# A change to a kernel

A Trainium2 kernel in raw Bass. Each change is traced through the code before it is run; then its result is given, and at the end why.

## The inputs

From the reference program:

~~~python
kernel_name = 'mk_gnn_preln_d2_gnn_r8_b7bef5'
~~~

The reference program's inputs, by name, type and shape:

~~~text
x: float32 [12500, 32]
src: int32 [200000]
dst: int32 [200000]
edge_attr_16: float32 [200000, 16]
L0_gnn_w1a: float32 [48, 96]
L0_gnn_b1a: float32 [96]
L0_gnn_w1b: float32 [96, 96]
L0_gnn_b1b: float32 [96]
L0_gnn_w2a: float32 [128, 48]
L0_gnn_b2a: float32 [48]
L0_gnn_w2b: float32 [48, 32]
L0_gnn_b2b: float32 [32]
~~~

## The kernel

This version passes the check below. Parts that the changes do not touch are left out, as marked.

~~~python
from contextlib import ExitStack
import concourse.bass as bass
from concourse import mybir
FP32 = mybir.dt.float32
BF16 = mybir.dt.bfloat16
FP16 = mybir.dt.float16
FP8 = mybir.dt.float8e3
U8 = mybir.dt.uint8
I32 = mybir.dt.int32
ALU = mybir.AluOpType
ACT = mybir.ActivationFunctionType
AX = mybir.AxisListType
P = 128
N = 12500
E = 200000
DN = 32
DE = 16
DI = DN + DE
DH = 2 * DI
STEPS = 10
ALPHA = 0.1
EPS = 1e-5
J = -(-N // P)
NP = P * J
NL = N - P * (J - 1)
G = 16
T = 1568
# ... lines 28 to 31 left out
ROUND = 12582912.0
ZB = 7
ZJ = J // ZB
ZW = ZJ * DN
SLOTS = 2
WD = 4
WBITS = 2
WINDOWS = NP // WD
WG = P // WD
WC = WD * J
TD = T + SLOTS * G
assert P == 1 << BITS and WD == 1 << WBITS and T == J * G and WC <= 512 and T % G == 0 and NP > N and EP >= E and J % ZB == 0 and ZW <= 512
def per_node(tile, d=DN):
    return tile.rearrange("p (j d) -> p j d", d=d)
def spread_over(column, d=DN):
    return column.unsqueeze(2).broadcast_to([P, J, d])
def row_vector(v):
    return v.rearrange("(a d) -> a d", a=1)
class Dram:
    def __init__(self, nc):
        dram = lambda name, shape, dt=FP32: nc.dram_tensor(name, shape, dt).ap()
        self.table = dram("row_table", (NP, DN))
        self.attrs = dram("attrs_padded", (EP, DE))
        self.keys = dram("edge_keys", (EP, 2))
        self.starts = dram("window_starts", (1, WINDOWS), I32)
        self.running = dram("running_sums", (P, TD, DH))
        self.counts = dram("edge_counts", (J + SLOTS, P, J, P), U8)
class Kept:
    def __init__(self, nc, ctx, dram, tag):
        self.tag, self.dram = tag, dram
        sb = lambda name, shape, dt=FP32: ctx.enter_context(nc.sbuf_tensor(f"{name}_{tag}", shape, dt))
        self.banks = ctx.enter_context(nc.psum_tensor(f"banks_{tag}", [P, 8, 512], FP32))
# ... lines 64 to 66 left out
        self.in_deg = sb("in_deg", [P, J])
        self.in_cap = sb("in_cap", [P, J])
        self.in_inv = sb("in_inv", [P, J])
        self.src_norm = sb("src_norm", [P, J])
        self.dst_norm = sb("dst_norm", [P, J])
        self.iota = sb("iota_row", [P, P])
        self.iota16 = sb("iota_row16", [P, P], BF16)
        self.ident = sb("identity", [P, P])
        self.zeros = sb("zeros", [P, 512])
        self.zeros16 = sb("zeros16", [P, P], BF16)
        self.w1a = sb("w1a_b1a", [P, DH])
# ... lines 78 to 82 left out
class Edges:
    def __init__(self, nc, ctx, tag):
        sb = lambda name, shape, dt=FP32: ctx.enter_context(nc.sbuf_tensor(f"{name}_{tag}", shape, dt))
        self.src = sb("src_ends", [P, T], I32)
        self.dst = sb("dst_ends", [P, T], I32)
        self.src_part = sb("src_part", [P, T])
        self.src_place = sb("src_place", [P, T])
        self.dst_part = sb("dst_part", [P, T])
        self.dst_place = sb("dst_place", [P, T])
def setup(nc, b, edges, ins):
    with ExitStack() as ctx:
        sem = lambda name: ctx.enter_context(nc.semaphore(f"{name}_{b.tag}"))
        sb = lambda name, shape, dt=FP32: ctx.enter_context(nc.sbuf_tensor(f"{name}_{b.tag}", shape, dt))
        filled, loaded, attrs_copied, iotas, ident_made, split = (
            sem("filled"), sem("loaded"), sem("attrs_copied"), sem("iotas"), sem("ident_made"), sem("split"))
        zero_rows = sb("zero_rows", [P, (EP - E) * DE // 64])
        iota_i = sb("iota_int", [P, P], I32)
        low, high = sb("end_low", [P, T], I32), sb("end_high", [P, T], I32)
        block = ctx.enter_context(nc.Block())
# ... lines 102 to 111 left out
            for tile, ends in ((edges.src, ins["src"]), (edges.dst, ins["dst"])):
# ... lines 113 to 127 left out
        def _(pool):
            nc.gpsimd.iota(iota_i[:, :], pattern=[[1, P]], base=0, channel_multiplier=0).then_inc(iotas, 1)
            nc.gpsimd.memset(b.ident[:, :], 0.0).then_inc(ident_made, 1)
            pool.wait_ge(ident_made, 1)
            nc.gpsimd.affine_select(out=b.ident[:, :], in_=b.ident[:, :], compare_op=ALU.not_equal, fill=1.0,
                                    base=0, pattern=[[-1, P]], channel_multiplier=1).then_inc(ident_made, 1)
            pool.wait_ge(ident_made, 2)
# ... lines 135 to 176 left out
        block = ctx.enter_context(nc.Block())
# ... lines 178 to 199 left out
        def _(act):
            act.wait_ge(done, 6)
            nc.scalar.sqrt(mean[:, :], var[:, :]).then_inc(rooted, 1)
def store_table(nc, b, tile):
    tag = b.tag
    with nc.semaphore(f"table_stored_{tag}") as stored, nc.Block() as block:
        @block.sync
        def _(sp):
            sp.dma_start(b.dram.table.rearrange("(p j) d -> p (j d)", j=J), tile[:, :]).then_inc(stored, 16)
            sp.wait_ge(stored, 16)
def degrees(nc, b, edges):
    with ExitStack() as ctx:
        sem = lambda name: ctx.enter_context(nc.semaphore(f"{name}_{b.tag}"))
        sb = lambda name, shape, dt=FP32: ctx.enter_context(nc.sbuf_tensor(f"{name}_{b.tag}", shape, dt))
        hot, used, summed, normed = sem("hot_made"), sem("hot_used"), sem("deg_summed"), sem("deg_normed")
        rooted = sem("deg_rooted")
        term, out_cap = sb("deg_newton", [P, J]), sb("out_cap", [P, J])
        part_hot = sb("part_hot", [P, 2, 2, G // 2, P], BF16)
        place_hot = sb("place_hot", [P, 2, 2, G // 2, J], BF16)
        count = b.banks
        block = ctx.enter_context(nc.Block())
# ... lines 221 to 243 left out
        def _(act):
            act.wait_ge(normed, 3)
            nc.scalar.sqrt(b.src_norm[:, :], out_cap[:, :]).then_inc(rooted, 1)
            nc.scalar.sqrt(b.dst_norm[:, :], b.in_cap[:, :]).then_inc(rooted, 1)
# ... lines 248 to 263 left out
def edge_sums(nc, b, edges, agg_tile, messages, s, tiles, third=None):
    idx, rows, turn, msg, part_hot, spread, w_third = tiles
    sums, work = b.banks, b.banks[:, ZB, :]
    sums_to = per_node(agg_tile[:, :], DH + 1) if messages else per_node(b.f[:, :])
    with nc.Block() as block:
# ... lines 269 to 272 left out
                pool.sem_inc(s["taken"], 1)
# ... lines 274 to 279 left out
            pool.inc_swdge_sem([s["gathered"]], [T * 16], mode="sub")
        if messages:
            @block.sync
            def _(sp):
                attrs = b.dram.attrs.rearrange("(p t) d -> p t d", t=T)
                with sp.Fori(0, T // G) as i:
                    sp.wait_ge(s["idx_ready"], i + 1)
                    sp.sem_inc(s["taken"], 1)
                    sp.dma_start(rows[:, :, DN:DI], attrs[:, bass.ds(i * G, G), :]).then_inc(s["attrs"], 16)
                    sp.wait_ge(s["attrs"], (i + 1) * 16)
                    sp.sem_inc(s["attrs_ready"], 1)
            @block.scalar
            def _(act):
                with act.Fori(0, T // G) as i:
                    for c in range(0, G, 2):
                        act.wait_ge(s["turned"], i * (G // 2) + c // 2 + 1)
                        nc.scalar.copy(turn[:, :], work[:, 0:P]).then_inc(s["turn_read"], 1)
# ... lines 297 to 302 left out
                nc.vector.tensor_copy(w_third[:, :], b.w1a[:, bass.ds(third * DN, DN)]).then_inc(s["ones"], 1)
# ... lines 304 to 312 left out
                        nc.vector.tensor_scalar(msg[:, r, :], work[:, 256:256 + DN], 0.0, None, ALU.max).then_inc(s["mix_read"], 1)
# ... lines 314 to 326 left out
                nc.vector.tensor_copy(to, sums[:, z, 0:ZW].rearrange("p (j d) -> p j d", d=DN)).then_inc(s["copied"], 1)
            dve.wait_ge(s["copied"], ZB)
        @block.tensor
        def _(pe):
# ... lines 331 to 335 left out
            pe.sem_inc(s["mix_read"], 1)
# ... lines 337 to 356 left out
            for z in range(ZB):
                last = zero(z, start=False, stop=True)
            last.then_inc(s["summed"], 1)
def node_mlp(nc, b, agg_tile):
    B = 2
    with ExitStack() as ctx:
        tag = b.tag
        sem = lambda name: ctx.enter_context(nc.semaphore(f"mlp_{name}_{tag}"))
        staged, turned, turn_read, agg_mixed, agg_read, hidden, hidden_read, out_made, out_added, filled = (
# ... lines 366 to 368 left out
        h_in = ctx.enter_context(nc.sbuf_tensor(f"h_in_{tag}", [P, B, DN], FP32))
# ... lines 370 to 372 left out
        mid = ctx.enter_context(nc.sbuf_tensor(f"mid_{tag}", [P, B * P], FP32))
        block = ctx.enter_context(nc.Block())
        ps = b.banks
        agg = per_node(agg_tile[:, :], DH + 1)
        h = per_node(b.h[:, :])
        @block.vector
        def _(dve):
# ... lines 380 to 384 left out
            with dve.Fori(0, J // B) as i:
                at = bass.ds(i * B, B)
# ... lines 387 to 398 left out
        def _(act):
            act.wait_ge(filled, 2)
            with act.Fori(0, J // B) as i:
                act.wait_ge(agg_mixed, i + 1)
                nc.scalar.copy(mix[:, :], ps[0:DH, 1, 0:B * P]).then_inc(agg_read, 1)
                act.wait_ge(hidden, i + 1)
                nc.scalar.activation(mid[0:DI, :], ps[0:DI, 2, 0:B * P], ACT.Relu, bias=b.b2a[:, :]).then_inc(hidden_read, 1)
        @block.tensor
        def _(pe):
            with pe.Fori(0, J // B) as i:
                pe.wait_ge(staged, 2 * i + 2)
                for c in range(B):
                    nc.tensor.transpose(ps[0:DH + 1, 0, c * P:(c + 1) * P], agg_in[:, c, :], b.ident[:, :])
                    last = nc.tensor.transpose(ps[0:DN, 4, c * P:(c + 1) * P], h_in[:, c, :], b.ident[:, :])
                last.then_inc(turned, 1)
                pe.wait_ge(turn_read, 2 * i + 2)
                nc.tensor.matmul(ps[0:DH, 1, 0:B * P], b.w1b[:, :], agg_t[:, :], start=True, stop=True).then_inc(agg_mixed, 1)
                pe.wait_ge(agg_read, i + 1)
                nc.tensor.matmul(ps[0:DI, 2, 0:B * P], b.w2a_h[:, :], h_t[:, :], start=True, stop=False)
                nc.tensor.matmul(ps[0:DI, 2, 0:B * P], b.w2a_agg[:, :], mix[:, :], start=False, stop=True).then_inc(hidden, 1)
                pe.wait_ge(hidden_read, i + 1)
                for c in range(B):
                    last = nc.tensor.matmul(ps[:, 3, c * DN:(c + 1) * DN], mid[0:65, c * P:(c + 1) * P], b.w2b[0:65, :],
                                            start=True, stop=True)
                last.then_inc(out_made, 1)
                pe.wait_ge(out_added, i + 1)
GATHER_SEMS = ("idx_ready", "taken", "rows_ready", "attrs", "attrs_ready", "turned", "turn_read", "ones", "mixed", "mix_read", "used", "hot",
               "summed", "copied", "scaled", "stored")
def general_layers(nc, b, edges, agg_tile):
    with ExitStack() as ctx:
        s = {name: ctx.enter_context(nc.semaphore(f"any_{name}")) for name in GATHER_SEMS}
        low, high = s["idx_ready"].num, s["stored"].num
        assert high - low == len(GATHER_SEMS) - 1
        s["gathered"] = ctx.enter_context(nc.semaphore("any_gathered"))
        sb = lambda name, shape, dt=FP32: ctx.enter_context(nc.sbuf_tensor(f"any_{name}", shape, dt))
        tiles = (sb("idx", [P, G], I32), sb("rows", [P, G, 64]), sb("turn", [P, P]), sb("msg", [P, 2, DN]),
                 sb("part_hot", [P, 2, P]), sb("spread", [P, 2, J * DN]), sb("w_third", [P, DN]))
        spread = tiles[5]
        def start_again():
            nc.gpsimd.sem_clear(range(low, high + 1))
            nc.all_engine_barrier()
        layer_norm_relu(nc, b, "in")
        store_table(nc, b, b.h)
        with nc.Fori(0, DH // DN) as third:
            edge_sums(nc, b, edges, agg_tile, True, s, tiles, third)
            start_again()
        node_mlp(nc, b, agg_tile)
        layer_norm_relu(nc, b, "mid")
        with nc.Block() as block:
            @block.vector
            def _(dve):
                nc.vector.tensor_copy(b.f[:, :], b.h[:, :]).then_inc(s["scaled"], 1)
                dve.wait_ge(s["scaled"], 1)
        start_again()
        with nc.Fori(0, STEPS) as step:
            with nc.Block() as block:
                @block.vector
                def _(dve):
                    nc.vector.tensor_tensor(per_node(spread[:, 0, :]), per_node(b.f[:, :]), spread_over(b.src_norm[:, :]),
                                            ALU.mult).then_inc(s["scaled"], 1)
                @block.sync
                def _(sp):
                    sp.wait_ge(s["scaled"], 1)
                    sp.dma_start(b.dram.table.rearrange("(p j) d -> p (j d)", j=J), spread[:, 0, :]).then_inc(s["stored"], 16)
                    sp.wait_ge(s["stored"], 16)
            start_again()
            edge_sums(nc, b, edges, agg_tile, False, s, tiles)
            start_again()
            with nc.Block() as block:
                @block.vector
                def _(dve):
                    combine(nc, dve, b, s["scaled"])
            start_again()
def combine(nc, dve, b, scaled):
    nc.vector.tensor_tensor(per_node(b.f[:, :]), per_node(b.f[:, :]), spread_over(b.dst_norm[:, :]), ALU.mult).then_inc(scaled, 1)
    dve.wait_ge(scaled, 1)
    nc.vector.tensor_scalar(b.f[:, :], b.f[:, :], 1.0 - ALPHA, None, ALU.mult).then_inc(scaled, 1)
    dve.wait_ge(scaled, 2)
    nc.vector.scalar_tensor_tensor(out=b.f[:, :], in0=b.h[:, :], scalar=ALPHA, in1=b.f[:, :], op0=ALU.mult,
                                   op1=ALU.add).then_inc(scaled, 1)
    dve.wait_ge(scaled, 3)
def store_result(nc, b, out):
    with nc.semaphore(f"result_added_{b.tag}") as added, nc.semaphore(f"result_stored_{b.tag}") as stored, nc.Block() as block:
        @block.vector
        def _(dve):
            nc.vector.tensor_tensor(b.f[:, :], b.f[:, :], b.x[:, :], ALU.add).then_inc(added, 1)
        @block.sync
        def _(sp):
            sp.wait_ge(added, 1)
# ... lines 488 to 493 stand in the diff
        edges = Edges(nc, ctx, "any")
        agg_tile = ctx.enter_context(nc.sbuf_tensor("agg_nodes_any", [P, J * (DH + 1)], FP32))
        setup(nc, b, edges, ins)
# ... lines 497 to 504 stand in the diff
    import numpy as np
    import concourse.bacc as bacc
    from concourse.bass_utils import run_bass_kernel_spmd
    nc = bacc.Bacc("TRN2", target_bir_lowering=False, num_devices=1)
    arrays, ins = {}, {}
    for name in INPUTS:
        a = np.ascontiguousarray(inputs[name])
        arrays[f"in_{name}"] = a
        ins[name] = nc.dram_tensor(f"in_{name}", a.shape, mybir.dt.from_np(a.dtype), kind="ExternalInput").ap()
    out = nc.dram_tensor("out_nodes", (N, DN), FP32, kind="ExternalOutput").ap()
    program(nc, ins, out)
    result = run_bass_kernel_spmd(nc, [arrays], core_ids=[0])
    return result.results[0]["out_nodes"]
~~~

## The check

Each version is built for the chip and then run in the instruction-level simulator with its race detector on. The run must end, and the outputs must be finite and agree with the reference within bounds. A version can fail by a data race, a semaphore race, a deadlock, NaN or inf, wrong values, a read of memory that it has not written, or a refusal by the build. The simulator fills memory that was never written with NaN and refuses most reads of bytes that still belong to an earlier tile.

## Change 1, to the kernel above

~~~diff
--- before.py
+++ after.py
@@ -488,6 +488,552 @@
             sp.dma_start(out[0:P * (J - 1), :].rearrange("(j p) d -> p j d", p=P), per_node(b.f[:, :])[:, 0:J - 1, :]).then_inc(stored, 16)
             sp.dma_start(out[P * (J - 1):N, :], b.f[0:NL, (J - 1) * DN:J * DN]).then_inc(stored, 16)
             sp.wait_ge(stored, 32)
+def prepare_sorted(nc, b, edges, ins, kept):
+    same, cont, last_row, unsorted = kept
+    with ExitStack() as ctx:
+        sem = lambda name: ctx.enter_context(nc.semaphore(f"{name}_{b.tag}"))
+        sb = lambda name, shape, dt=FP32: ctx.enter_context(nc.sbuf_tensor(f"{name}_{b.tag}", shape, dt))
+        made, keyed, first_in, summed, counted, moved, starts_out, starts_in, tri = (
+            sem("prep_made"), sem("keys_made"), sem("next_first_in"), sem("below_summed"), sem("prep_counted"),
+            sem("keys_stored"), sem("starts_stored"), sem("starts_turned"), sem("triangle_made"))
+        node = sb("dst_number", [P, T])
+        keys = sb("keys", [P, T, 2])
+        window = sb("dst_window", [P, T], I32)
+        inner = sb("dst_in_window", [P, T], I32)
+        window_f, inner_f = sb("dst_window_f", [P, T]), sb("dst_in_window_f", [P, T])
+        next_i, next_f = sb("next_first_int", [P, 1], I32), sb("next_first", [P, 1])
+        below, ones = sb("triangle", [P, P]), sb("ones", [P, P])
+        column, through = sb("column_count", [P, J]), sb("columns_through", [P, J])
+        start, last = sb("node_start", [P, J]), sb("node_last", [P, J])
+        part, turned_starts = sb("last_part", [P, J]), sb("turned_starts", [J, WG], I32)
+        drop = sb("drop_any", [P, T])
+        block = ctx.enter_context(nc.Block())
+        @block.gpsimd
+        def _(pool):
+            nc.gpsimd.memset(ones[:, :], 1.0).then_inc(tri, 1)
+            nc.gpsimd.memset(below[:, :], 1.0).then_inc(tri, 1)
+            pool.wait_ge(tri, 2)
+            nc.gpsimd.affine_select(out=below[:, :], in_=below[:, :], compare_op=ALU.is_gt, fill=0.0, base=0,
+                                    pattern=[[1, P]], channel_multiplier=-1).then_inc(tri, 1)
+        @block.sync
+        def _(sp):
+            sp.wait_ge(made, 1)
+            sp.dma_start(next_i[0:P - 2, :], ins["dst"][T:T * (P - 1)].rearrange("(p t) -> p t", t=T)[:, 0:1],
+                         allow_slow_non_contiguous=True).then_inc(first_in, 16)
+            sp.dma_start(next_i[P - 2:P - 1, :], ins["dst"][T * (P - 1):T * (P - 1) + 1].rearrange("(p t) -> p t", t=1)) \
+                .then_inc(first_in, 16)
+            sp.wait_ge(keyed, 2)
+            sp.dma_start(b.dram.keys.rearrange("(p t) k -> p (t k)", t=T), keys[:, :, :].rearrange("p t k -> p (t k)")) \
+                .then_inc(moved, 16)
+            sp.wait_ge(starts_in, 1)
+            sp.dma_start(b.dram.starts.rearrange("a (j w) -> (a j) w", w=WG), turned_starts[:, :]).then_inc(starts_out, 16)
+            sp.wait_ge(starts_out, 16)
+            sp.wait_ge(moved, 16)
+        @block.vector
+        def _(dve):
+            n = [0]
+            def step(ins_):
+                n[0] += 1
+                ins_.then_inc(made, 1)
+                dve.wait_ge(made, n[0])
+            step(nc.vector.memset(next_i[:, :], NP))
+            step(nc.vector.scalar_tensor_tensor(out=node[:, :], in0=edges.dst_place[:, :], scalar=float(P),
+                                                in1=edges.dst_part[:, :], op0=ALU.mult, op1=ALU.add))
+            step(nc.vector.memset(same[:, :], 0.0))
+            step(nc.vector.tensor_tensor(same[:, 1:T], node[:, 1:T], node[:, 0:T - 1], ALU.is_equal))
+            dve.wait_ge(first_in, 32)
+            step(nc.vector.tensor_copy(next_f[:, :], next_i[:, :]))
+            step(nc.vector.tensor_tensor(cont[:, :], next_f[:, :], node[:, T - 1:T], ALU.is_equal))
+            step(nc.vector.tensor_tensor(drop[:, 1:T], node[:, 1:T], node[:, 0:T - 1], ALU.is_lt))
+            step(nc.vector.tensor_tensor(drop[:, 0:1], next_f[:, :], node[:, T - 1:T], ALU.is_lt))
+            step(nc.vector.memset(unsorted[:, :], 0.0))
+            step(nc.vector.tensor_reduce(unsorted[:, 0:1], drop[:, :], AX.X, ALU.max))
+            step(nc.vector.tensor_scalar(window[:, :], edges.dst[:, :], WBITS, None, ALU.logical_shift_right))
+            step(nc.vector.tensor_scalar(inner[:, :], edges.dst[:, :], WD - 1, None, ALU.bitwise_and))
+            step(nc.vector.tensor_copy(window_f[:, :], window[:, :]))
+            step(nc.vector.tensor_copy(inner_f[:, :], inner[:, :]))
+            nc.vector.tensor_copy(keys[:, :, 0:1], edges.src_part[:, :].unsqueeze(2)).then_inc(keyed, 1)
+            step(nc.vector.scalar_tensor_tensor(out=inner_f[:, :], in0=edges.src_place[:, :], scalar=float(WD),
+                                                in1=inner_f[:, :], op0=ALU.mult, op1=ALU.add))
+            step(nc.vector.scalar_tensor_tensor(out=inner_f[:, :], in0=window_f[:, :], scalar=float(WC),
+                                                in1=inner_f[:, :], op0=ALU.mult, op1=ALU.add))
+            step(nc.vector.tensor_scalar(node[:, :], node[:, :], float(N), float(2 * NP * J), ALU.is_ge, ALU.mult))
+            nc.vector.tensor_tensor(keys[:, :, 1:2], inner_f[:, :].unsqueeze(2), node[:, :].unsqueeze(2), ALU.add).then_inc(keyed, 1)
+            dve.wait_ge(summed, 1)
+            step(nc.vector.tensor_copy(column[:, :], b.banks[:, 1, 0:J]))
+            step(nc.vector.tensor_tensor_scan(through[:, :], column[:, :], b.zeros[:, 0:J], 0.0, ALU.add, ALU.add))
+            step(nc.vector.tensor_tensor(start[:, :], through[:, :], column[:, :], ALU.subtract))
+            step(nc.vector.tensor_tensor(start[:, :], start[:, :], b.banks[:, 0, 0:J], ALU.add))
+            nc.vector.tensor_copy(column[:, :], start[:, :]).then_inc(counted, 1)
+            step(nc.vector.tensor_tensor(last[:, :], start[:, :], b.in_deg[:, :], ALU.add))
+            step(nc.vector.tensor_scalar(last[:, :], last[:, :], -1.0, 0.0, ALU.add, ALU.max))
+            step(nc.vector.tensor_scalar(part[:, :], last[:, :], 1.0 / T, 0.5 / T - 0.5, ALU.mult, ALU.add))
+            step(nc.vector.tensor_scalar(part[:, :], part[:, :], ROUND, None, ALU.add))
+            step(nc.vector.tensor_scalar(part[:, :], part[:, :], ROUND, None, ALU.subtract))
+            step(nc.vector.tensor_scalar(part[:, :], part[:, :], float(TD - T), float(TD - T), ALU.mult, ALU.add))
+            step(nc.vector.tensor_tensor(last_row[:, :], last[:, :], part[:, :], ALU.add))
+            dve.wait_ge(summed, 2)
+            step(nc.vector.tensor_copy(turned_starts[:, :].unsqueeze(2),
+                                       b.banks[0:J, 2, 0:P].rearrange("j (w d) -> j w d", d=WD)[:, :, 0:1]))
+            dve.sem_inc(starts_in, 1)
+            dve.wait_ge(keyed, 2)
+        @block.tensor
+        def _(pe):
+            pe.wait_ge(tri, 3)
+            nc.tensor.matmul(b.banks[:, 0, 0:J], below[:, :], b.in_deg[:, :], start=True, stop=True)
+            nc.tensor.matmul(b.banks[:, 1, 0:J], ones[:, :], b.in_deg[:, :], start=True, stop=True).then_inc(summed, 1)
+            pe.wait_ge(counted, 1)
+            nc.tensor.transpose(b.banks[0:J, 2, 0:P], start[:, :], b.ident[:, :]).then_inc(summed, 1)
+def messages_and_counts(nc, b, edges, same, tail):
+    Q = 4
+    QC, QW = G // Q, WG // Q
+    with ExitStack() as ctx:
+        sem = lambda name: ctx.enter_context(nc.semaphore(f"{name}_{b.tag}"))
+        sb = lambda name, shape, dt=FP32: ctx.enter_context(nc.sbuf_tensor(f"{name}_{b.tag}", shape, dt))
+        gathered = [sem(f"gathered{s}") for s in range(SLOTS)]
+        attrs_in = [sem(f"attrs_in{s}") for s in range(SLOTS)]
+        keys_in = [sem(f"keys_in{s}") for s in range(SLOTS)]
+        sums_out = [sem(f"sums_out{s}") for s in range(SLOTS)]
+        counts_out = [sem(f"counts_out{s}") for s in range(SLOTS)]
+        indexed, taken, passed, turned, turn_read, mixed, mix_read, summed = (
+            sem("indexed"), sem("rows_taken"), sem("passed"), sem("pairs_turned"), sem("pairs_read"), sem("mixed"),
+            sem("mix_read"), sem("run_summed"))
+        hot, counted, count_read, local_made, filled, starts_in, tailed = (
+            sem("window_hot"), sem("window_counted"), sem("counts_read"), sem("keys_local"), sem("loop_filled"),
+            sem("starts_loaded"), sem("tail_kept"))
+        idx = sb("idx", [P, SLOTS, G], I32)
+        rows = sb("rows", [P, SLOTS, G, 64])
+        turn = sb("turn", [P, 2, 2 * P])
+        sums = sb("run_sums", [P, SLOTS, G, DH])
+        starts = sb("starts", [1, WINDOWS], I32)
+        keys = sb("window_keys", [P, SLOTS, WG, 2])
+        local = sb("local_keys", [P, SLOTS, WG])
+        base = sb("window_base", [P, 1])
+        iota_i, iota_w = sb("iota_wide_int", [P, WC], I32), sb("iota_wide", [P, WC], FP16)
+        part_hot = sb("window_src_hot", [P, 2, QW, P], BF16)
+        place_hot = sb("window_place_hot", [P, 2, QW, WC], BF16)
+        stage = sb("count_stage", [P, SLOTS, J, P], U8)
+        block = ctx.enter_context(nc.Block())
+        T_BANK, M_BANK, C_BANK = (0, 1), (2, 3), (4, 6)
+        n_loops = J // SLOTS
+        @block.gpsimd
+        def _(pool):
+            nc.gpsimd.iota(iota_i[:, :], pattern=[[1, WC]], base=0, channel_multiplier=0).then_inc(filled, 1)
+            with pool.Fori(0, n_loops) as i:
+                for s in range(SLOTS):
+                    g = i * SLOTS + s
+                    pool.wait_ge(turned, (g + 1) * Q)
+                    pool.sem_inc(taken, 1)
+                    nc.gpsimd.tensor_copy(idx[:, s, :], edges.src[:, bass.ds(g * G, G)]).then_inc(indexed, 1)
+                    pool.wait_ge(indexed, g + 1)
+                    pool.sem_inc(taken, 1)
+                    for c in range(G):
+                        pool.indirect_dma_start(out=rows[:, s, c, 0:DN], out_offset=None, in_=b.dram.table,
+                                                in_offset=bass.IndirectOffsetOnAxis(ap=idx[:, s, c:c + 1], axis=0)) \
+                            .then_inc(gathered[s], 16)
+        @block.sync
+        def _(sp):
+            sp.dma_start(starts[:, :], b.dram.starts).then_inc(starts_in, 16)
+            sp.wait_ge(starts_in, 16)
+            attrs = b.dram.attrs.rearrange("(p t) d -> p t d", t=T)
+            firsts = [sp.alloc_register(f"window_first{w}") for w in range(8)]
+            sp.wait_ge(filled, 6)
+            def store(s, at):
+                sp.dma_start(b.dram.running[:, bass.ds(at * G, G) if not isinstance(at, int) else slice(at * G, (at + 1) * G), :],
+                             sums[:, s, :, :]).then_inc(sums_out[s], 16)
+                sp.dma_start(b.dram.counts[bass.ds(at, 1)].rearrange("a p j c -> (a p) (j c)"),
+                             stage[:, s, :, :].rearrange("p j c -> p (j c)")).then_inc(counts_out[s], 16)
+            with sp.Fori(0, n_loops) as i:
+                for s in range(SLOTS):
+                    g = i * SLOTS + s
+                    sp.wait_ge(turned, (g + 1) * Q)
+                    sp.sem_inc(passed, 1)
+                    sp.dma_start(rows[:, s, :, DN:DI], attrs[:, bass.ds(g * G, G), :]).then_inc(attrs_in[s], 16)
+                    sp.wait_ge(summed, g * G + G + 1)
+                    sp.wait_ge(count_read, (g + 1) * (WG // 2))
+                    sp.sem_inc(passed, 1)
+                    store(s, g)
+                    sp.wait_ge(hot, (g + 1) * (2 * WG))
+                    sp.sem_inc(passed, 1)
+                    for w in range(0, WG, 8):
+                        for k in range(0, 8, 4):
+                            sp.reg_load(firsts[k:k + 4], starts[0:1, bass.ds(g * WG + (w + k), 4)])
+                        for k in range(8):
+                            first = sp.snap(firsts[k], min_val=0, max_val=E)
+                            sp.dma_start(keys[:, s, w + k, :], b.dram.keys[bass.ds(first, P), :]).then_inc(keys_in[s], 16)
+            for s in range(SLOTS):
+                sp.wait_ge(summed, SLOTS * G + J * G - (SLOTS - 1 - s) * G)
+                sp.wait_ge(count_read, (SLOTS + J - (SLOTS - 1 - s)) * (WG // 2))
+                store(s, J + s)
+            for s in range(SLOTS):
+                sp.wait_ge(sums_out[s], (n_loops + 1) * 16)
+                sp.wait_ge(counts_out[s], (n_loops + 1) * 16)
+        @block.vector
+        def _(dve):
+            nc.vector.memset(rows[:, :, :, DN:64], 0.0).then_inc(filled, 1)
+            nc.vector.memset(sums[:, :, :, :], 0.0).then_inc(filled, 1)
+            nc.vector.memset(stage[:, :, :, :], 0).then_inc(filled, 1)
+            nc.vector.memset(base[:, :], 0.0).then_inc(filled, 1)
+            dve.wait_ge(filled, 5)
+            nc.vector.memset(rows[:, :, :, DI:DI + 1], 1.0).then_inc(filled, 1)
+            nc.vector.tensor_copy(iota_w[:, :], iota_i[:, :]).then_inc(filled, 1)
+            dve.wait_ge(filled, 7)
+            dve.sem_inc(hot, SLOTS * 2 * WG)
+            dve.sem_inc(summed, SLOTS * G)
+            with dve.Fori(0, n_loops) as i:
+                for s in range(SLOTS):
+                    g = i * SLOTS + s
+                    dve.wait_ge(keys_in[s], (i + 1) * (WG * 16))
+                    nc.vector.tensor_scalar(local[:, s, :].unsqueeze(2), keys[:, s, :, 1:2], base[:, :], None,
+                                            ALU.subtract).then_inc(local_made, 1)
+                    dve.wait_ge(local_made, g * 2 + 1)
+                    nc.vector.tensor_scalar(base[:, :], base[:, :], float(WG * WC), None, ALU.add).then_inc(local_made, 1)
+                    for q in range(Q):
+                        dve.wait_ge(counted, g * (WG // 2) + (q + 1) * (QW // 2))
+                        for w in range(QW):
+                            k = q * QW + w
+                            nc.vector.tensor_scalar(part_hot[:, q % 2, w, :], b.iota16[:, :], keys[:, s, k, 0:1], None,
+                                                    ALU.is_equal).then_inc(hot, 1)
+                            nc.vector.tensor_scalar(place_hot[:, q % 2, w, :], iota_w[:, :], float(k * WC), local[:, s, k:k + 1],
+                                                    ALU.add, ALU.is_equal).then_inc(hot, 1)
+                        for c in range(q * QC, (q + 1) * QC):
+                            if c % QC == 0:
+                                dve.wait_ge(mix_read, g * Q + q + 2)
+                            before = sums[:, s, c - 1, :] if c else sums[:, 1 - s, G - 1, :]
+                            dve.wait_ge(summed, SLOTS * G + g * G + c)
+                            nc.vector.scalar_tensor_tensor(out=sums[:, s, c, :], in0=before, scalar=same[:, bass.ds(g * G + c, 1)],
+                                                           in1=sums[:, s, c, :], op0=ALU.mult, op1=ALU.add).then_inc(summed, 1)
+            dve.wait_ge(summed, SLOTS * G + T)
+            nc.vector.tensor_copy(tail[:, :], sums[:, SLOTS - 1, G - 1, :]).then_inc(tailed, 1)
+            dve.wait_ge(tailed, 1)
+        @block.scalar
+        def _(act):
+            act.wait_ge(filled, 7)
+            act.sem_inc(turn_read, 1)
+            act.sem_inc(mix_read, 1)
+            act.sem_inc(count_read, SLOTS * (WG // 2))
+            with act.Fori(0, n_loops) as i:
+                for s in range(SLOTS):
+                    g = i * SLOTS + s
+                    def read_counts(r):
+                        at = C_BANK[r % 2]
+                        act.wait_ge(counted, SLOTS * (QW // 2) + g * (WG // 2) + (r + 1))
+                        to = stage[:, s, :, 2 * r * WD:(2 * r + 2) * WD].bitcast(FP8).rearrange("p j (w d) -> p w j d", d=WD)
+                        of = b.banks[:, at:at + 2, 0:WC].rearrange("p w (j d) -> p w j d", d=WD)
+                        nc.scalar.activation(to, of, ACT.Copy, scale=0.5, saturate=False).then_inc(count_read, 1)
+                    act.wait_ge(counts_out[s], (i + 1) * 16)
+                    act.wait_ge(sums_out[s], (i + 1) * 16)
+                    act.sem_inc(passed, 1)
+                    for q in range(Q):
+                        m = q % 2
+                        act.wait_ge(turned, SLOTS * Q + g * Q + (q + 1))
+                        nc.scalar.copy(turn[:, m, :], b.banks[:, T_BANK[m], 0:2 * P]).then_inc(turn_read, 1)
+                        read_counts(q * (QW // 2))
+                        read_counts(q * (QW // 2) + 1)
+                        act.wait_ge(mixed, g * Q + (q + 1))
+                        nc.scalar.activation(sums[:, s, q * QC:(q + 1) * QC, :],
+                                             b.banks[:, M_BANK[m], 0:QC * DH].rearrange("p (c d) -> p c d", d=DH),
+                                             ACT.Relu).then_inc(mix_read, 1)
+                        read_counts(q * (QW // 2) + 2)
+                        read_counts(q * (QW // 2) + 3)
+        @block.tensor
+        def _(pe):
+            pe.sem_inc(turned, SLOTS * Q)
+            pe.sem_inc(counted, SLOTS * (QW // 2))
+            with pe.Fori(0, n_loops) as i:
+                for s in range(SLOTS):
+                    g = i * SLOTS + s
+                    def count(r):
+                        pe.wait_ge(hot, SLOTS * 2 * WG + g * (2 * WG) + 4 * (r + 1))
+                        pe.wait_ge(count_read, g * (WG // 2) + (r + WG - 1))
+                        for k in range(2):
+                            w = (2 * r + k) % QW
+                            m = (r // (QW // 2)) % 2
+                            last = nc.tensor.matmul(b.banks[:, C_BANK[r % 2] + k, 0:WC], part_hot[:, m, w, :],
+                                                    place_hot[:, m, w, :], start=True, stop=True)
+                        last.then_inc(counted, 1)
+                    pe.wait_ge(gathered[s], (i + 1) * (G * 16))
+                    pe.wait_ge(attrs_in[s], (i + 1) * 16)
+                    for q in range(Q):
+                        m = q % 2
+                        for k in range(QC // 2):
+                            c = q * QC + 2 * k
+                            last = nc.tensor.transpose(b.banks[:, T_BANK[m], k * P:(k + 1) * P],
+                                                       rows[:, s, c:c + 2, :].rearrange("p c d -> p (c d)"), b.ident[:, :])
+                        last.then_inc(turned, 1)
+                        count(q * (QW // 2))
+                        count(q * (QW // 2) + 1)
+                        pe.wait_ge(turn_read, g * Q + (q + 2))
+                        pe.wait_ge(mix_read, g * Q + (q + 1))
+                        for k in range(QC):
+                            at = 64 * (k % 2)
+                            last = nc.tensor.matmul(b.banks[:, M_BANK[m], k * DH:(k + 1) * DH],
+                                                    turn[at:at + DI + 1, m, (k // 2) * P:(k // 2 + 1) * P],
+                                                    b.w1a[at:at + DI + 1, :], start=True, stop=True)
+                        last.then_inc(mixed, 1)
+                        count(q * (QW // 2) + 2)
+                        count(q * (QW // 2) + 3)
+def sums_of_nodes(nc, b, edges, agg_tile, cont, last_row, tail):
+    C = 7
+    with ExitStack() as ctx:
+        sem = lambda name: ctx.enter_context(nc.semaphore(f"{name}_{b.tag}"))
+        sb = lambda name, shape, dt=FP32: ctx.enter_context(nc.sbuf_tensor(f"{name}_{b.tag}", shape, dt))
+        fetched = [sem(f"fetched{s}") for s in range(SLOTS)]
+        pointed, copied, has_made, spread_made, carried, added, passed = (
+            sem("pointed"), sem("copied"), sem("has_made"), sem("carry_spread"), sem("carried"), sem("carry_added"),
+            sem("fetch_passed"))
+        idx, got = sb("last_idx", [P, SLOTS, C], I32), sb("last_rows", [P, SLOTS, C, DH])
+        has = sb("has_edges", [P, J])
+        end_hot, spread = sb("end_hot", [P, P]), sb("carry_rows", [P, J * DN])
+        block = ctx.enter_context(nc.Block())
+        agg = per_node(agg_tile[:, :], DH + 1)
+        rows_of = b.dram.running.rearrange("p t d -> (p t) d")
+        @block.gpsimd
+        def _(pool):
+            with pool.Fori(0, J // (C * SLOTS)) as i:
+                for s in range(SLOTS):
+                    g = i * SLOTS + s
+                    pool.wait_ge(copied, g + 1)
+                    pool.sem_inc(passed, 1)
+                    nc.gpsimd.tensor_copy(idx[:, s, :], last_row[:, bass.ds(g * C, C)]).then_inc(pointed, 1)
+                    pool.wait_ge(pointed, g + 1)
+                    pool.sem_inc(passed, 1)
+                    for c in range(C):
+                        pool.indirect_dma_start(out=got[:, s, c, :], out_offset=None, in_=rows_of,
+                                                in_offset=bass.IndirectOffsetOnAxis(ap=idx[:, s, c:c + 1], axis=0)) \
+                            .then_inc(fetched[s], 16)
+        @block.vector
+        def _(dve):
+            dve.sem_inc(copied, SLOTS)
+            nc.vector.tensor_scalar(has[:, :], b.in_deg[:, :], 0.0, None, ALU.is_gt).then_inc(has_made, 1)
+            nc.vector.tensor_scalar(end_hot[:, :], b.iota[:, :], edges.dst_part[:, T - 1:T], cont[:, :],
+                                    ALU.is_equal, ALU.mult).then_inc(has_made, 1)
+            dve.wait_ge(has_made, 2)
+            with dve.Fori(0, J // (C * SLOTS)) as i:
+                for s in range(SLOTS):
+                    g = i * SLOTS + s
+                    dve.wait_ge(fetched[s], (i + 1) * (C * 16))
+                    at = bass.ds(g * C, C)
+                    nc.vector.tensor_tensor(agg[:, at, 0:DH], got[:, s, :, :],
+                                            has[:, at].unsqueeze(2).broadcast_to([P, C, DH]), ALU.mult).then_inc(copied, 1)
+            dve.wait_ge(copied, SLOTS + J // C)
+            for third in range(DH // DN):
+                if third:
+                    dve.wait_ge(carried, third)
+                nc.vector.scalar_tensor_tensor(
+                    out=per_node(spread[:, :]), in0=spread_over(b.iota[:, 0:J]), scalar=edges.dst_place[:, T - 1:T],
+                    in1=tail[:, third * DN:(third + 1) * DN].unsqueeze(1).broadcast_to([P, J, DN]),
+                    op0=ALU.is_equal, op1=ALU.mult).then_inc(spread_made, 1)
+                dve.wait_ge(carried, third + 1)
+                for z in range(ZB):
+                    to = agg[:, z * ZJ:(z + 1) * ZJ, third * DN:(third + 1) * DN]
+                    nc.vector.tensor_tensor(to, to, b.banks[:, z, 0:ZW].rearrange("p (j d) -> p j d", d=DN),
+                                            ALU.add).then_inc(added, 1)
+                dve.wait_ge(added, (third + 1) * ZB)
+        @block.tensor
+        def _(pe):
+            for third in range(DH // DN):
+                pe.wait_ge(spread_made, third + 1)
+                if third:
+                    pe.wait_ge(added, third * ZB)
+                for z in range(ZB):
+                    last = nc.tensor.matmul(b.banks[:, z, 0:ZW], end_hot[:, :], spread[:, z * ZW:(z + 1) * ZW],
+                                            start=True, stop=True)
+                last.then_inc(carried, 1)
+SPLITS = 3
+WF = SPLITS * DN + 1
+TILES = 4
+HEAD = J % TILES
+BLOCKS = J // TILES
+KC = 14
+CHUNKS = J // KC
+assert HEAD == 2 and BLOCKS % 2 == 0 and J % KC == 0
+def propagate(nc, b, exact):
+    with ExitStack() as ctx:
+        sem = lambda name: ctx.enter_context(nc.semaphore(f"{name}_{b.tag}"))
+        sb = lambda name, shape, dt=FP32: ctx.enter_context(nc.sbuf_tensor(f"{name}_{b.tag}", shape, dt))
+        chunk_in = [sem(f"chunk_in{k}") for k in range(CHUNKS)]
+        head_in, prepared, started, swept, drained, folded, fresh, passed, chain, stacked = (
+            sem("head_in"), sem("prop_prepared"), sem("prop_started"), sem("chunk_used"), sem("block_drained"),
+            sem("block_folded"), sem("parts_fresh"), sem("sweep_passed"), sem("fresh_chain"), sem("stack_made"))
+        folds_read = sem("folds_read")
+        parts = sb("feature_parts", [P, 2, J, WF], BF16)
+        head = sb("head_counts", [P, HEAD, J, P], U8)
+        ring = sb("count_ring", [P, CHUNKS, TILES, KC, P], U8)
+        drain = sb("drained", [WF, 2, TILES * P])
+        stack = sb("stacked_identities", [WF, DN + 1])
+        gain = sb("target_gain", [P, J])
+        expect = sb("expected_in_deg", [P, J])
+        scaled, rest = sb("scaled", [P, TILES * DN]), sb("rest", [P, TILES * DN])
+        block = ctx.enter_context(nc.Block())
+        SWEEP, FOLD = (0, 1), (2, 3)
+        steps2 = STEPS // 2
+        CHAIN = 3 + 2 * SPLITS
+        @block.sync
+        def _(sp):
+            sp.dma_start(head[:, :, :, :].rearrange("p a j c -> p a (j c)"),
+                         b.dram.counts[SLOTS:SLOTS + HEAD].rearrange("a p j c -> p a (j c)")).then_inc(head_in, 16)
+            with sp.Fori(0, STEPS) as t:
+                with sp.Fori(0, BLOCKS) as m:
+                    for k in range(CHUNKS):
+                        sp.wait_ge(swept, t * (BLOCKS * CHUNKS) + m * CHUNKS + (k + 1))
+                        sp.sem_inc(passed, 1)
+                        sp.dma_start(ring[:, k, :, :, :].rearrange("p a j c -> p a (j c)"),
+                                     b.dram.counts[bass.ds(m * TILES + (SLOTS + HEAD), TILES), :, k * KC:(k + 1) * KC, :]
+                                     .rearrange("a p j c -> p a (j c)")).then_inc(chunk_in[k], 16)
+            for k in range(CHUNKS):
+                sp.wait_ge(chunk_in[k], STEPS * BLOCKS * 16)
+        @block.gpsimd
+        def _(pool):
+            nc.gpsimd.memset(stack[:, :], 0.0).then_inc(stacked, 1)
+            for k in range(SPLITS):
+                pool.wait_ge(stacked, k + 1)
+                nc.gpsimd.affine_select(out=stack[:, 0:DN], in_=stack[:, 0:DN], compare_op=ALU.not_equal, fill=2.0,
+                                        base=-k * DN, pattern=[[-1, DN]], channel_multiplier=1).then_inc(stacked, 1)
+            nc.gpsimd.affine_select(out=stack[:, DN:DN + 1], in_=stack[:, DN:DN + 1], compare_op=ALU.not_equal, fill=2.0,
+                                    base=-SPLITS * DN, pattern=[[0, 1]], channel_multiplier=1).then_inc(stacked, 1)
+            pool.wait_ge(prepared, 1)
+            nc.gpsimd.affine_select(out=expect[:, J - 1:J], in_=expect[:, J - 1:J], compare_op=ALU.is_ge, fill=0.0,
+                                    base=NL - 1, pattern=[[0, 1]], channel_multiplier=-1).then_inc(stacked, 1)
+        @block.scalar
+        def _(act):
+            def drain_block(n, parity, cols):
+                nc.scalar.copy(drain[:, parity, 0:cols], b.banks[0:WF, SWEEP[parity], 0:cols]).then_inc(drained, 1)
+            act.sem_inc(drained, 1)
+            act.wait_ge(started, 1)
+            drain_block(0, 0, HEAD * P)
+            with act.Fori(0, STEPS) as t:
+                with act.Fori(0, BLOCKS // 2) as mm:
+                    for odd in (1, 0):
+                        act.wait_ge(swept, (t * BLOCKS + mm * 2) * CHUNKS + (3 - odd) * CHUNKS)
+                        act.wait_ge(folded, t * (BLOCKS + 1) + mm * 2 + (2 - odd))
+                        drain_block(None, odd, TILES * P)
+                act.wait_ge(started, t + 2)
+                act.wait_ge(folded, (t + 1) * (BLOCKS + 1) + 1)
+                drain_block(None, 0, HEAD * P)
+        @block.vector
+        def _(dve):
+            nc.vector.tensor_copy(expect[:, :], b.in_deg[:, :]).then_inc(prepared, 1)
+            nc.vector.memset(parts[:, :, :, SPLITS * DN:WF], 1.0).then_inc(prepared, 1)
+            nc.vector.tensor_scalar(gain[:, :], b.dst_norm[:, :], 1.0 - ALPHA, None, ALU.mult).then_inc(prepared, 1)
+            nc.vector.tensor_tensor(per_node(b.f[:, :]), per_node(b.h[:, :]), spread_over(b.src_norm[:, :]), ALU.mult).then_inc(prepared, 1)
+            for k in range(SPLITS):
+                dve.wait_ge(prepared, 4 + 2 * k)
+                part = parts[:, 0, :, k * DN:(k + 1) * DN]
+                nc.vector.tensor_copy(part, per_node(b.f[:, :])).then_inc(prepared, 1)
+                if k < SPLITS - 1:
+                    dve.wait_ge(prepared, 5 + 2 * k)
+                    nc.vector.tensor_tensor(per_node(b.f[:, :]), per_node(b.f[:, :]), part, ALU.subtract).then_inc(prepared, 1)
+            dve.wait_ge(stacked, SPLITS + 3)
+            dve.sem_inc(folds_read, 1)
+            def new_features(n, side, parity, at, tiles):
+                dve.wait_ge(folded, n + 2)
+                got = per_node(b.banks[:, FOLD[parity], 0:tiles * (DN + 1)], DN + 1)
+                where = at if isinstance(at, slice) else bass.ds(at, tiles)
+                t1, t2 = per_node(scaled[:, 0:tiles * DN]), per_node(rest[:, 0:tiles * DN])
+                f, h = per_node(b.f[:, :])[:, where, :], per_node(b.h[:, :])[:, where, :]
+                spread = lambda column: column[:, where].unsqueeze(2).broadcast_to([P, tiles, DN])
+                steps = [0]
+                def step(ins_):
+                    steps[0] += 1
+                    ins_.then_inc(chain, 1)
+                    dve.wait_ge(chain, n * CHAIN + steps[0])
+                step(nc.vector.tensor_tensor(exact[:, where].unsqueeze(2), got[:, :, DN:DN + 1], expect[:, where].unsqueeze(2),
+                                             ALU.is_equal))
+                step(nc.vector.tensor_tensor(t1, got[:, :, 0:DN], spread(gain), ALU.mult))
+                dve.sem_inc(folds_read, 1)
+                step(nc.vector.scalar_tensor_tensor(out=f, in0=h, scalar=ALPHA, in1=t1, op0=ALU.mult, op1=ALU.add))
+                step(nc.vector.tensor_tensor(t1, f, spread(b.src_norm), ALU.mult))
+                for k in range(SPLITS):
+                    part = parts[:, 1 - side, where, k * DN:(k + 1) * DN]
+                    of, left = (t1, t2) if k % 2 == 0 else (t2, t1)
+                    step(nc.vector.tensor_copy(part, of))
+                    if k < SPLITS - 1:
+                        step(nc.vector.tensor_tensor(left, of, part, ALU.subtract))
+                assert steps[0] == CHAIN
+                dve.sem_inc(fresh, 1)
+            with dve.Fori(0, steps2) as tt:
+                for side in range(2):
+                    n = (tt * 2 + side) * (BLOCKS + 1)
+                    new_features(n, side, 0, slice(0, HEAD), HEAD)
+                    with dve.Fori(0, BLOCKS // 2) as mm:
+                        for odd in (1, 0):
+                            new_features(n + (mm * 2 + (2 - odd)), side, odd, mm * (2 * TILES) + (HEAD + (1 - odd) * TILES), TILES)
+        @block.tensor
+        def _(pe):
+            def sweep_tile(bank, cols, side, j, matrix):
+                return nc.tensor.matmul(b.banks[0:WF, bank, 0:cols], parts[:, side, j, :], matrix.bitcast(FP8),
+                                        start=(j == 0), stop=(j == J - 1))
+            def fold(parity, tiles):
+                for a in range(tiles):
+                    last = nc.tensor.matmul(b.banks[:, FOLD[parity], a * (DN + 1):(a + 1) * (DN + 1)],
+                                            drain[:, parity, a * P:(a + 1) * P], stack[:, :], start=True, stop=True)
+                last.then_inc(folded, 1)
+            def head_block(side, known, before):
+                for j in range(J):
+                    if j in before:
+                        before[j]()
+                    if (j - HEAD) % TILES == 0 or j == 0:
+                        known(0 if j == 0 else (j - HEAD) // TILES + 1)
+                    last = sweep_tile(SWEEP[0], HEAD * P, side, j, head[:, :, j, :])
+                return last
+            pe.wait_ge(stacked, SPLITS + 3)
+            pe.wait_ge(head_in, 16)
+            pe.sem_inc(swept, CHUNKS)
+            pe.wait_ge(prepared, 3 + 2 * SPLITS)
+            pe.sem_inc(folded, 1)
+            head_block(0, lambda n: None, {}).then_inc(started, 1)
+            with pe.Fori(0, steps2) as tt:
+                for side in range(2):
+                    t = tt * 2 + side
+                    with pe.Fori(0, BLOCKS // 2) as mm:
+                        for odd in (1, 0):
+                            u = 1 if odd else 0
+                            n = t * (BLOCKS + 1) + mm * 2 + (1 - u)
+                            for k in range(CHUNKS):
+                                pe.wait_ge(chunk_in[k], (t * BLOCKS + mm * 2 + (1 - u) + 1) * 16)
+                                if k == 0:
+                                    pe.wait_ge(drained, n + 1)
+                                pe.sem_inc(passed, 1)
+                                for j in range(k * KC, (k + 1) * KC):
+                                    last = sweep_tile(SWEEP[u], TILES * P, side, j, ring[:, k, :, j - k * KC, :])
+                                last.then_inc(swept, 1)
+                                if k == 0:
+                                    pe.wait_ge(drained, n + 2)
+                                    pe.wait_ge(folds_read, n + 1)
+                                    pe.sem_inc(passed, 1)
+                                    fold(1 - u, TILES)
+                    last_n = t * (BLOCKS + 1) + BLOCKS
+                    def known(n_block, side=side, last_n=last_n):
+                        pe.wait_ge(fresh, last_n - BLOCKS + n_block + 1)
+                        pe.sem_inc(passed, 1)
+                    def last_fold(last_n=last_n):
+                        pe.wait_ge(drained, last_n + 2)
+                        pe.wait_ge(folds_read, last_n + 1)
+                        pe.sem_inc(passed, 1)
+                        fold(0, TILES)
+                    pe.wait_ge(drained, last_n + 2)
+                    pe.sem_inc(passed, 1)
+                    head_block(1 - side, known, {KC: last_fold}).then_inc(started, 1)
+def needs_general(nc, b, exact, unsorted, flag):
+    with nc.semaphore("flag_made") as made, nc.semaphore("flag_turned") as turned, \
+            nc.sbuf_tensor("bad_rows", [P, 2], FP32) as bad, nc.Block() as block:
+        @block.vector
+        def _(dve):
+            nc.vector.tensor_reduce(bad[:, 0:1], exact[:, :], AX.X, ALU.min).then_inc(made, 1)
+            dve.wait_ge(made, 1)
+            nc.vector.tensor_scalar(bad[:, 0:1], bad[:, 0:1], -1.0, 1.0, ALU.mult, ALU.add).then_inc(made, 1)
+            dve.wait_ge(made, 2)
+            nc.vector.tensor_tensor(bad[:, 0:1], bad[:, 0:1], unsorted[:, :], ALU.max).then_inc(made, 1)
+            dve.wait_ge(turned, 1)
+            nc.vector.tensor_reduce(bad[0:1, 1:2], b.banks[0:1, 0, 0:P], AX.X, ALU.max).then_inc(made, 1)
+            dve.wait_ge(made, 4)
+            nc.vector.tensor_copy(flag[:, :], bad[0:1, 1:2]).then_inc(made, 1)
+            dve.wait_ge(made, 5)
+        @block.tensor
+        def _(pe):
+            pe.wait_ge(made, 3)
+            nc.tensor.matmul(b.banks[0:1, 0, 0:P], bad[:, 0:1], b.ident[:, :], start=True, stop=True).then_inc(turned, 1)
 def general_way(nc, ins, out, dram):
     with ExitStack() as ctx:
         b = Kept(nc, ctx, dram, "any")
@@ -497,8 +1043,35 @@
         degrees(nc, b, edges)
         general_layers(nc, b, edges, agg_tile)
         store_result(nc, b, out)
+def fast_way(nc, ins, out, dram, flag):
+    with ExitStack() as ctx:
+        b = Kept(nc, ctx, dram, "fast")
+        exact = ctx.enter_context(nc.sbuf_tensor("counts_exact", [P, J], FP32))
+        unsorted = ctx.enter_context(nc.sbuf_tensor("unsorted", [P, 1], FP32))
+        with ExitStack() as edge_ctx:
+            sb = lambda name, shape: edge_ctx.enter_context(nc.sbuf_tensor(name, shape, FP32))
+            edges = Edges(nc, edge_ctx, "fast")
+            same, cont, last_row, tail = sb("same_target", [P, T]), sb("run_goes_on", [P, 1]), sb("last_row", [P, J]), sb("last_sums", [P, DH])
+            setup(nc, b, edges, ins)
+            degrees(nc, b, edges)
+            layer_norm_relu(nc, b, "in")
+            store_table(nc, b, b.h)
+            prepare_sorted(nc, b, edges, ins, (same, cont, last_row, unsorted))
+            messages_and_counts(nc, b, edges, same, tail)
+            agg_tile = sb("agg_nodes_fast", [P, J * (DH + 1)])
+            sums_of_nodes(nc, b, edges, agg_tile, cont, last_row, tail)
+            node_mlp(nc, b, agg_tile)
+        layer_norm_relu(nc, b, "mid")
+        propagate(nc, b, exact)
+        needs_general(nc, b, exact, unsorted, flag)
+        store_result(nc, b, out)
 def program(nc, ins, out):
-    general_way(nc, ins, out, Dram(nc))
+    dram = Dram(nc)
+    with nc.sbuf_tensor("general_flag", [1, 1], I32) as flag:
+        fast_way(nc, ins, out, dram, flag)
+        bad = nc.values_load(flag[0:1, 0:1], min_val=0, max_val=1)
+        with nc.If(bad > 0):
+            general_way(nc, ins, out, dram)
 INPUTS = ["x", "src", "dst", "edge_attr_16", "L0_gnn_w1a", "L0_gnn_b1a", "L0_gnn_w1b", "L0_gnn_b1b",
           "L0_gnn_w2a", "L0_gnn_b2a", "L0_gnn_w2b", "L0_gnn_b2b"]
 def kernel(**inputs):
~~~

### Trace

1. The diff, hunk by hunk.
 - `prepare_sorted`: new SBUF tiles, banks 0 to 2, semaphores `made`, `keyed`, `first_in`, `summed`, `counted`, `starts_in`; DRAM `keys`, `starts`.
 - `messages_and_counts`: two slots, banks 0 to 7, DRAM `running`, `counts`.
 - `sums_of_nodes`: gathers from `running`, banks 0 to 6.
 - `propagate`: banks 0 to 3, ring of 7 chunks, `drain`, `parts`.
 - `needs_general`: bank 0, `flag`.
 - `fast_way` calls these; `program` puts `general_way` under `nc.If(bad > 0)`.

2. Space. `Kept` is partly hidden, so an exact total cannot be formed. `Edges` is 6*6272 = 37632 bytes. The messages stage adds about 80 KB, mainly `stage` 25088, `place_hot` 12544, `starts` 12544, `sums` 12288. `propagate` adds `parts` 38024, `head` 25088, `ring` 50176, `drain` 4096, after the edges are released. The visible sums lie well below 208 KiB.

3. Do the `prepare_sorted` waits reach their counts? `next_i` is set first, and sync waits `made` 1 before two DMAs; vector waits `first_in` 32. Row 127 keeps NP from the memset. `keyed` reaches 2 after both key columns. `summed` 1 follows the second matmul, so bank 0 is also complete, since matmuls complete in program order. The transpose into bank 2 waits `counted` 1, which follows the finished `start`. Each addition reads at most one PSUM operand, as the Trainium skill's PSUM page requires of VectorE. Closed.

4. Is the running-sum row right? `part` becomes floor(last/1568), and `last_row` = last + 32*part + 32. A row of `running` has TD = 1600 places, and `store(s, g)` stores the sums of group g-2, hence the shift of 32. With last = 1568, part = 1, the result is 1632 = 1600 + 32. Groups 0 to 97 are stored in the loop and 98, 99 after it, so all 1600 places are written.

5. Slots in `messages_and_counts`. `turned` starts at 8; reloading `rows` for g waits 4(g+1), and group g-2 ends at 8+4(g-1), the same. `hot` starts at 128; g waits 64(g+1), the end of group g-2. `count_read` starts at 32; g waits 16(g+1), likewise. `summed` starts at 32; the wait 16g+17 adds the first run of group g-1, the one that reads `sums[:, 1 - s, G - 1, :]`. For g = 0 it needs 17 of 32. For g = 1 it needs 33, given by group 0, whose keys and store were issued before. For g = 97 the need is 1569, given by group 96's first column. No cycle appears, because sync always issues a group's keys before it waits on that group's vector work.

6. Do the count banks collide? Count r writes 4,5 or 6,7. It waits `count_read` 16g+r+31, which is 32+16g+(r-1), so count r-2 was read. Scalar reads after `counted` 8+16g+r+1. `place_hot[q%2]` waits `counted` 16g+4(q+1), meaning quarter q-2 has finished. Banks 0/1 and 2/3 alternate under `turn_read` and `mix_read` in the same way. At q = 0, g = 0: `turn_read` needs 2 (1 plus one copy), and `mix_read` needs 1. Closed.

7. Is `base` read before its update lands? The update's own count is not awaited directly, and the Trainium skill warns that the pipeline drain alone does not protect a read after write. After the update, the vector queue issues 64 `hot` instructions and sixteen `summed` ones, and it waits on `summed` 32+16g+c before each of the latter. Those waits are met by later instructions of a FIFO engine. The earlier update has therefore landed before the next group's `local`.

8. Count encoding. The key is window*392 + place*4 + inner, at most about 1.23 million; dropped targets get 2*12544*98 added. All lie below 2^24. `iota_w` reaches 391, exact in FP16. Counts are halved into FP8, and `stack` fills 2.0, which restores them. A window with more than 128 edges lowers the counted column, and `exact` then selects the general path.

9. Window starts: `max_val=E` allows 200000, and 200128 lies inside the padded keys. Where the padding targets sit is in left-out lines, so no start above E is shown.

10. `sums_of_nodes`: `copied` begins at 2, and slot g waits g+1, the end of g-2; `fetched` waits 112(i+1), seven DMAs. Carry: thirds alternate through `spread_made`, `carried`, `added` (7, 14, 21). PE waits `added` before overwriting the banks. Closed.

11. `propagate` indices. Blocks per step: head plus 24, so 25. After draining index b, `drained` = b+2; after folding, `folded` = b+2; after reading, `folds_read` = b+2. PE at current index n+1 waits `drained` n+1, freeing the bank of n-1; then n+2 and `folds_read` n+1 before `fold(1 - u)`. Head index 25 reuses drain slot 0 right after index 24; scalar waits `folded` 26, which is index 24 folded. Ring: load m waits `swept` 7m+k+1, chunk k of m-1. The last trip, t = 9, needs `folded` 251 and index 249 supplies it.

12. `CHAIN` is 9: four operations, three copies, two subtractions. `head_block(1 - side)` waits `fresh` 25t+1 through 25t+25, with the last fold issued at j = 14, before the wait for block 24 at j = 94. No deadlock.

13. Does any fold read unwritten bytes? At t = 0, mm = 0 the head drain writes `drain[:, 0, 0:256]`, while `fold(0, TILES)` reads 512 columns. Columns 256 to 511 then hold nothing written under that name. They feed only fold columns 66 to 131, and `new_features` with `HEAD` tiles reads 0 to 65. Each later fold group has its own `start=True` and overwrites those columns before anything reads them. So the values are discarded. By offset, `drain` falls about where `stage` lay, whose small FP8 bytes form finite words. Whether the simulator objects to that operand remains the open risk.

14. `needs_general`: `made` 3 lets PE transpose column 0; vector waits `turned` 1, then writes `flag` and waits 5. Every block ends before `values_load`.

15. Weighing: the semaphore counts, banks and indices agree throughout. The riskiest access is step 13's head fold, closed for values by `got` using only `tiles * (DN + 1)` columns, though it could be reported as an unwritten read. The forecast is a pass, with that reservation.

Verdict before the run: it passes the check (chance of passing: 70 in 100).

### Result

The version failed with a data race.

~~~text
PsumBankConflict: PSUM bank conflict (core 0): PE WRITE(banks_fast) and the earlier PE WRITE(banks_fast) both use PSUM bank 2, partitions 0-31, and nothing orders them: the earlier instruction is PE instruction #3150 and engine PE is only synchronized with PE instructions through #3145. PSUM collision: two Tensor Engine matmuls from different row tiles (stationary operands at SBUF partitions 0 and 64, tiling mode 64x128) write the same PSUM bank quadrant (partitions 0-127 and 0-127) without ordering. The PE array runs different row tiles of one tiling mode concurrently; on trn2 this is NRT error 1004 (PSUM_COLLISION) at 4 or more fp32 columns per matmul and silently wrong sums at 1-2 columns.
Prior Instruction I-2276 :  PE Matmult wait:S[mix_read_fast]>=R[PE_tmp_2273] out=[dt.float32@banks_fast_set+1024:[[4096, 128], [1, 96]]] in=[dt.float32@w1a_b1a_fast_set:[[96, 49], [1, 96]], dt.float32@turn_fast_set:[[512, 49], [1, 128]]] start_tensor_calc=True stop_tensor_calc=True tile_size=(64, 128) tile_position=(0, 0) 
Current Instruction I-2277 :  PE Matmult out=[dt.float32@banks_fast_set+1120:[[4096, 128], [1, 96]]] in=[dt.float32@w1a_b1a_fast_set+6144:[[96, 49], [1, 96]], dt.float32@turn_fast_set+32768:[[512, 49], [1, 128]]] start_tensor_calc=True stop_tensor_calc=True tile_size=(64, 128) tile_position=(64, 0) 
~~~

## Trying a fix

The message names two TensorE writes to bank 2: the prior one uses stationary rows from partition 0 and starts at column 1024, the current one uses rows from partition 64 and starts at 1120. In `messages_and_counts`, `at = 64 * (k % 2)` alternates row tiles, while every `k` writes `b.banks[:, M_BANK[m], k * DH:(k + 1) * DH]`. With `DH` 96, `k` 0 and 1 give those columns. The change's message loop has no wait between them; disjoint columns do not help, since the Trainium skill's PSUM page forbids concurrent row tiles in one bank and quadrant. All eight banks are taken, so a repair must order the tiles: even `k` first, then a completion wait, then odd `k`. A separate semaphore leaves the counts of `mixed` alone. No other printed matmul pair alternates row tiles.

~~~diff
--- before.py
+++ after.py
@@ -602,4 +602,5 @@
             sem("window_hot"), sem("window_counted"), sem("counts_read"), sem("keys_local"), sem("loop_filled"),
             sem("starts_loaded"), sem("tail_kept"))
+        half_mixed = sem("half_mixed")
         idx = sb("idx", [P, SLOTS, G], I32)
         rows = sb("rows", [P, SLOTS, G, 64])
@@ -766,10 +767,13 @@
                         pe.wait_ge(turn_read, g * Q + (q + 2))
                         pe.wait_ge(mix_read, g * Q + (q + 1))
-                        for k in range(QC):
-                            at = 64 * (k % 2)
-                            last = nc.tensor.matmul(b.banks[:, M_BANK[m], k * DH:(k + 1) * DH],
-                                                    turn[at:at + DI + 1, m, (k // 2) * P:(k // 2 + 1) * P],
-                                                    b.w1a[at:at + DI + 1, :], start=True, stop=True)
-                        last.then_inc(mixed, 1)
+                        for half in range(2):
+                            at = 64 * half
+                            if half:
+                                pe.wait_ge(half_mixed, g * Q + (q + 1))
+                            for k in range(half, QC, 2):
+                                last = nc.tensor.matmul(b.banks[:, M_BANK[m], k * DH:(k + 1) * DH],
+                                                        turn[at:at + DI + 1, m, (k // 2) * P:(k // 2 + 1) * P],
+                                                        b.w1a[at:at + DI + 1, :], start=True, stop=True)
+                            last.then_inc(mixed if half else half_mixed, 1)
                         count(q * (QW // 2) + 2)
                         count(q * (QW // 2) + 3)
~~~

Each quarter raises `half_mixed` once, so `g * Q + (q + 1)` is reached exactly when both even matmuls have landed. The odd pair then raises `mixed` as before, and the bank's next use still waits on `mix_read`. One semaphore is added and no tile. The run stopped early in the message stage, so later stages remain untried; the head fold's read of undrained columns is the chief remaining risk, and a pass is somewhat likelier than a failure. Chance of passing: 64 in 100.

The patched version read memory that it had not written, or went out of bounds.

~~~text
RuntimeError: Attempt to read data for sbuf tensor drained_fast (id: 99) accessed memory that's potentially conflicting with
  - count_stage_fast (line 592, 
~~~

### A second try, on top of the first

The row-tile error is gone and the run reaches `propagate`, so the first cause held; a second fault that it hid now shows. The message, cut after `(line 592,`, refuses a read of `drained_fast` whose bytes may still belong to `count_stage_fast`, the closed stage's `stage`. Step 13 saw the read: the head drain writes `drain[:, 0, 0:HEAD * P]`, 256 columns, but the first `fold(1 - u, TILES)` in `propagate` uses all 512. Columns 256 to 511 of parity 0 have no writer before that; parity 1 is drained whole before its first fold. The repair must write that half before PE's first fold. Pool does so as its last set-up write, counted by `stacked`, because a shorter fold would need another case inside the runtime loop.

~~~diff
--- before.py
+++ after.py
@@ -900,4 +900,5 @@
             nc.gpsimd.affine_select(out=expect[:, J - 1:J], in_=expect[:, J - 1:J], compare_op=ALU.is_ge, fill=0.0,
                                     base=NL - 1, pattern=[[0, 1]], channel_multiplier=-1).then_inc(stacked, 1)
+            nc.gpsimd.memset(drain[:, 0, HEAD * P:TILES * P], 0.0).then_inc(stacked, 1)
         @block.scalar
         def _(act):
@@ -929,5 +930,5 @@
                     dve.wait_ge(prepared, 5 + 2 * k)
                     nc.vector.tensor_tensor(per_node(b.f[:, :]), per_node(b.f[:, :]), part, ALU.subtract).then_inc(prepared, 1)
-            dve.wait_ge(stacked, SPLITS + 3)
+            dve.wait_ge(stacked, SPLITS + 4)
             dve.sem_inc(folds_read, 1)
             def new_features(n, side, parity, at, tiles):
@@ -982,5 +983,5 @@
                     last = sweep_tile(SWEEP[0], HEAD * P, side, j, head[:, :, j, :])
                 return last
-            pe.wait_ge(stacked, SPLITS + 3)
+            pe.wait_ge(stacked, SPLITS + 4)
             pe.wait_ge(head_in, 16)
             pe.sem_inc(swept, CHUNKS)
~~~

`stacked` now totals 7: the `stack` memset, three selects, the column select, the `expect` select and the new memset. PE waits for all seven before its first matmul, and ScalarE drains only after PE raises `started`, so the zeros are ordered before every fold and later drain. No tile or semaphore is added. The rest of `propagate` and `needs_general` is untried, so a further fault could still show, but their recounted waits hold. Chance of passing: 82 in 100.

The patched version passed the check.

The run confirms both repairs in simulation; the patched version was not run on a chip. It cures both faults: the row tiles no longer overlap within a quarter, an overlap given up, and PE reads only written columns of `drain`.

"so a repair must order the tiles" is false: `pe.wait_ge(mix_read, g * Q + (q + 1))` leaves banks 2 and 3 free, so each could take one row tile. VectorE's raised `stacked` wait is unneeded, since it never reads `drain` and the memset's increment follows the six counted ones in Pool's queue.

## Why change 1 failed

It is left to software to keep different row tiles of one tiling mode from writing one bank and quadrant at the same time. Nothing protected these lines earlier: change 1 introduced them. A chip would be expected to show this fault, error 1004 (not run on a chip).

For the fold, the check judges bytes read, even if their results are discarded. On a chip the leftovers reach only fold columns that `got` leaves out, so the added memset changes no output and only satisfies the check.

The trace in hindsight. Step 6 went wrong: "Banks 0/1 and 2/3 alternate under `turn_read` and `mix_read` in the same way ... Closed." It checked PE against the scalar reader and the reuse between quarters, but assumed that the four matmuls inside one quarter are harmless together. Step 3's "matmuls complete in program order" does not cover that, since row tiles of one tiling mode run concurrently. The printed `at = 64 * (k % 2)` and the bank index that does not change with `k` would have shown it. Step 15 repeats the error when it says that the banks agree throughout.

Step 13 found the second fault, and the second run bore it out, including its guess that `stage` lay beneath. Its argument that the values are discarded holds for the result but does not answer the check, which refuses the read itself. Step 15 should have weighed that as a failure to mend, because one write of those columns before the first fold removes it, as in the patched version.

To carry over. Where matmuls of one tiling mode take their operands from different row tiles (start partitions such as 0, 32, 64 and 96), check that row tiles which may overlap never write the same PSUM bank and quadrant, even at disjoint columns; and, to pass this check, see that every byte a matmul reads is written under its own tensor's name before it is read, even where an earlier tensor wrote the same bytes and even where the result is discarded.
